# A change to a kernel

A Trainium2 kernel in raw Bass. Each change is traced through the code before it is run; then its result is given, and at the end why.

## The inputs

From the reference program:

~~~python
kernel_name = 'mk_gnn_preln_d1_gnn_r8_5a9f36'
_drawn_inputs = setup_inputs
def setup_inputs(seed: int=0):
    np.random.seed(seed)
    _w = jnp.asarray
    def _rec_inputs():
        import jax
        import jax.numpy as jnp
        _gk = jax.random.key(seed)
        x = -0.000202 + 1 * jax.random.normal(jax.random.fold_in(_gk, 1), (6250, 64), jnp.float32)
        src = jax.random.randint(jax.random.fold_in(_gk, 2), (200000,), 0, 6250, jnp.int32)
        dst = jax.random.randint(jax.random.fold_in(_gk, 3), (200000,), 0, 6250, jnp.int32)
        _o = jnp.argsort(dst, stable=True)
        src = src[_o]
        dst = dst[_o]
        return (x, src, dst)
    x, src, dst = _rec_inputs()
    def _L0_gnn_setup():
        import jax, jax.numpy as jnp
        import numpy as np
        N_NODES = 12500
        N_EDGES = 200000
        D = 64
        def _ngcf_conv(x, W1, W2, src, dst, n_nodes):
            ones = jnp.ones(src.shape[0], dtype=x.dtype)
            deg_out = jnp.clip(jax.ops.segment_sum(ones, src, num_segments=n_nodes), 1.0)
            deg_in = jnp.clip(jax.ops.segment_sum(ones, dst, num_segments=n_nodes), 1.0)
            norm = jax.lax.rsqrt(deg_out[src] * deg_in[dst])
            h_src = x[src]
            h_dst = x[dst]
            msg = (h_src @ W1 + h_src * h_dst @ W2) * norm[:, None]
            agg = jax.ops.segment_sum(msg, dst, num_segments=n_nodes)
            return x @ W1 + agg
        key = jax.random.key(seed)
        ks = jax.random.split(key, 8)
        s = 1.0 / np.sqrt(D)
        return {'x': jax.random.normal(ks[0], (N_NODES, D), dtype=jnp.float32), 'edge_src': jax.random.randint(ks[1], (N_EDGES,), 0, N_NODES, dtype=jnp.int32), 'edge_dst': jax.random.randint(ks[2], (N_EDGES,), 0, N_NODES, dtype=jnp.int32), 'W1_1': jax.random.normal(ks[3], (D, D), dtype=jnp.float32) * s, 'W2_1': jax.random.normal(ks[4], (D, D), dtype=jnp.float32) * s, 'W1_2': jax.random.normal(ks[5], (D, D), dtype=jnp.float32) * s, 'W2_2': jax.random.normal(ks[6], (D, D), dtype=jnp.float32) * s}
    _L0_gnn_all = _L0_gnn_setup()
    _L0_gnn_in = {k: v for k, v in _L0_gnn_all.items() if k in ('W1_1', 'W2_1', 'W1_2', 'W2_2')}
    del _L0_gnn_all
    return {'x': x, 'src': src, 'dst': dst, 'L0_gnn_W1_1': _L0_gnn_in['W1_1'], 'L0_gnn_W2_1': _L0_gnn_in['W2_1'], 'L0_gnn_W1_2': _L0_gnn_in['W1_2'], 'L0_gnn_W2_2': _L0_gnn_in['W2_2']}
def setup_inputs(seed=0):
    import zlib
    import numpy as np
    out = dict(_drawn_inputs(seed))
    spreads = {}
    factors = {}
    for name, (base, spread) in spreads.items():
        noise = np.random.default_rng([zlib.crc32(name.encode()), seed]).standard_normal(out[name].shape)
        drawn = base * np.exp(spread * noise) if base else spread * noise
        out[name] = jnp.asarray(drawn.astype(out[name].dtype))
    for name, factor in factors.items():
        out[name] = (out[name] * factor).astype(out[name].dtype)
    return out
~~~

## The kernel

This version passes the check below. Parts that the changes do not touch are left out, as marked.

~~~python
from contextlib import ExitStack
import numpy as np
import concourse.bass as bass
from concourse import mybir
ACT = mybir.ActivationFunctionType
ALU = mybir.AluOpType
AX = mybir.AxisListType
BF16 = mybir.dt.bfloat16
FP16 = mybir.dt.float16
FP8 = mybir.dt.float8e4
FP8E5 = mybir.dt.float8e5
F32 = mybir.dt.float32
I16 = mybir.dt.int16
I32 = mybir.dt.int32
U8 = mybir.dt.uint8
N, E, F = 6250, 200000, 64
T = 49
NP = T * 128
HC = 1584
D = 3
CH = T + 1
W = 2088
GW = 168
GD = GW * D
NG = 13
# ... lines 26 to 32 stand in the diff
CHUNKS = E // CHUNK
EP = 205056
FAR = 1 << 20
KM = 8192
A_ONE = 512.0
# ... lines 38 to 40 left out
UW = 24
BW = 8
UB = UW // BW
RES = NG - 1 - NB
# ... lines 45 to 50 left out
PARTS = ((3, 5), (5, 8), (8, 11), (11, 14), (14, 17), (0, 3))
NPART = len(PARTS)
def group_windows(g):
    return min(GW, W - g * GW)
def tiles_done(g):
    return T if g == NG - 1 else GD * (g + 1) // 128
def host_arrays(x, src, dst, w11, w21, w12, w22):
# ... lines 58 to 68 left out
    xt = np.zeros((F, NP), x.dtype)
# ... lines 70 to 76 left out
C_ID, C_Q = 0, 128
# ... lines 78 to 80 left out
def constants():
# ... lines 82 to 85 left out
    c[:, C_G:C_G + NG] = GD * np.arange(NG)
    return c
class Count:
    def __init__(self, sem):
        self.sem, self.n = sem, 0
    def up(self, instruction):
        instruction.then_inc(self.sem, 1)
        self.n += 1
        return self.n
SEQ = list(range(RES, NG - 1)) + list(range(RES)) + [NG - 1]
ORDER = [(1, g) for g in range(NG)] + [(2, g) for g in SEQ]
# ... lines 97 to 102 stand in the diff
SEGMENTS += [(tiles_done(g - 1), tiles_done(g)) for g in range(NG - 3, NG)]
NF1 = len(FIRST_PIECES)
NF2 = len(SEGMENTS)
def features_at(layer, t):
    pieces = FIRST_PIECES if layer == 1 else SEGMENTS
    return 1 + next(i for i, (a, b) in enumerate(pieces) if a <= t < b) + (NF1 if layer == 2 else 0)
def row_tiles(g):
    return (0 if g == 0 else tiles_done(g - 1)), tiles_done(g)
def out_n(g):
    return min(group_windows(g) * D, N - g * GD)
# ... lines 113 to 131 left out
def parts_for(g, k0, k1):
    last = g * GW + k1 * UW - 1
# ... lines 134 to 138 left out
def build(nc, sd, dl, lasts, srch, xr, xt, w, cst, out):
    ctx = ExitStack()
    def sb(name, shape, dt):
        return ctx.enter_context(nc.sbuf_tensor(name, shape, dt))
    def sem(name):
        return ctx.enter_context(nc.semaphore(name))
    def scratch(name, shape, dt):
        return nc.dram_tensor(name, shape, dt, kind="Internal").ap()
# ... lines 147 to 150 left out
    first_dram = scratch("first_dram", [WP, 1], I32)
# ... lines 152 to 156 left out
    H0_BANK = {len(H0_AT) + j: b for j, b in enumerate((6, 3, 4, 5, 2))}
    RING = 3
    C = sb("C", [128, C_END], F32)
    wt = sb("wt", [128, 2 * F], F32)
# ... lines 161 to 170 stand in the diff
    S = sb("S", [128, 4 * NP + 4 * CH * LAST], FP8)
    hT = S[:, 0:4 * NP].bitcast(F32)
    AL = S[:, 4 * NP:4 * NP + 4 * CH * LAST]
    OH_BYTES = 2 * UW * (128 + 2 * CH) + PIECE * R8 * 4 + 2 * 2 * UW * R8 * 2 + 12 * WP
    OH = sb("OH", [128, OH_BYTES], FP8)
    oh_at = [0]
    def take_oh(n, dt, size):
        v = OH[:, oh_at[0]:oh_at[0] + n * size].bitcast(dt)
        oh_at[0] += n * size
        assert oh_at[0] <= OH_BYTES
        return v
    oh_lo = take_oh(2 * UW * 64, I16, 2).rearrange("p (b x) -> p b x", b=2)
    oh_hi = take_oh(2 * UW * CH, BF16, 2).rearrange("p (b x) -> p b x", b=2)
# ... lines 184 to 193 stand in the diff
    rows = sb("rows", [128, T, F], F32)
    sm = sb("sm", [128, 1408], F32)
    i1 = sb("i1", [128, 2, WG], I32)
    row = sb("row", [1, 132], F32)
    xi = sb("xi", [128, 6], I32)
    sd8 = sb("sd8", [128, 2], I32)
    io = sb("io", [128, GD], FP16)
    ring = sb("ring", [128, RING, UB * CH], F32)
    xoh = sb("xoh", [128, 2, GD], FP16)
    xg = sb("xg", [128, 2, 2 * F], FP16)
# ... lines 204 to 231 left out
    def bank(b, n=1):
        return PS[:, 512 * b:512 * (b + n)]
# ... lines 234 to 253 left out
    part16 = lay(3 * PT3, I16, 2).rearrange("p (k x) -> p k x", k=3)
    part_q = lay(2 * PT3, BF16, 2).rearrange("p (k x) -> p k x", k=2)
    keys = AL[0:1, 0:4 * WP].bitcast(F32)
    idf = C[:, C_ID:C_ID + 128]
# ... lines 258 to 264 left out
    gs_16 = g_sd.bitcast(I16).rearrange("p (w n c) -> p w n c", n=XS, c=4)[:, :, 0:128, 0]
    s_last, s_cst, s_idf, s_w, s_x = (sem(f"s_{x}") for x in ("last", "cst", "idf", "w", "x"))
# ... lines 267 to 277 stand in the diff
    v_own, v_oh, v_tab, v_part, v_neg, v_diag = (sem(f"v_{x}") for x in ("own", "oh", "tab", "part", "neg", "diag"))
    v_idx = [sem(f"v_idx{i}") for i in range(2)]
    v_sub, v_var, v_rn, v_norm, v_idb = (sem(f"v_{x}") for x in ("sub", "var", "rn", "norm", "idb"))
    v_key, v_top, v_w8, v_e8, v_off, v_x8 = (sem(f"v_{x}") for x in ("key", "top", "w8", "e8", "off", "x8"))
    v_degi, v_dinv, v_dego, v_dro = (sem(f"v_{x}") for x in ("degi", "dinv", "dego", "dro"))
    v_rows, v_gq, v_xoh, v_t, v_m, v_u, v_o = (sem(f"v_{x}") for x in ("rows", "gq", "xoh", "t", "m", "u", "o"))
    v_gm, v_two, v_sc, v_chk, v_sort, v_bad, v_flag = (
        sem(f"v_{x}") for x in ("gm", "two", "sc", "chk", "sort", "bad", "flag"))
    a_in, a_part, a_chunk, a_below, a_v = (sem(f"a_{x}") for x in ("in", "part", "chunk", "below", "v"))
    a_sq, a_root, a_tr, a_h0, a_h, a_a, a_gq = (sem(f"a_{x}") for x in ("sq", "root", "tr", "h0", "h", "a", "gq"))
    a_y, a_e, a_g = (sem(f"a_{x}") for x in ("y", "e", "g"))
    p_tr, p_v, p_h0, p_a, p_h, p_l = (sem(f"p_{x}") for x in ("tr", "v", "h0", "a", "h", "l"))
    p_half, p_e, p_g, p_sc, p_flag = (sem(f"p_{x}") for x in ("half", "e", "g", "sc", "flag"))
    ended = sem("ended")
# ... lines 292 to 303 left out
    def sums(u):
        return (bank(UB * (u % 2), UB).rearrange("p (b x) -> p b x", b=UB)[:, :, 0:CH * (BW + 1)]
# ... lines 306 to 309 left out
    def acc(i):
        return bank(i % 3)
    def acc_nodes(i, p0, p1):
        return acc(i)[p0:p1, 0:D * group_windows(ORDER[i][1])].rearrange("p (j w) -> p w j", j=D)
    def by_window(x):
        return x.rearrange("p (w j) -> p w j", j=D)
# ... lines 316 to 336 stand in the diff
                        gqs[layer][:, t0:t1, :]).then_inc(signal, 16)
        def spill(g):
            e.wait_ge(a_a, LAST_OF[g] + 1)
            e.dma_start(a_dram[g], a_buf(g).bitcast(I32)).then_inc(s_aw[g % NB], 16)
        def reload(i, half):
            layer, g = ORDER[i + NB]
            e.wait_ge(p_half, 2 * i + half + 1)
# ... lines 344 to 346 left out
                else:
                    e.wait_ge(s_aw[g % NB], 64)
# ... lines 349 to 358 stand in the diff
        e.dma_start(C[:, 0:C_Q], cst[:, 0:C_Q]).then_inc(s_idf, 16)
        e.dma_start(wt[:, :], w).then_inc(s_w, 16)
# ... lines 361 to 373 left out
        e.dma_start(dinv_dram.rearrange("a (w q j) -> (a q) w j", w=WG, j=D),
                    r_i.rearrange("p (w j) -> p w j", j=D)).then_inc(s_dv, 16)
# ... lines 376 to 379 left out
                                  ap=[[1, 8], [0, 128 // 8], [1, 1]])).then_inc(s_key[4], 16)
        for g in MADE[6:9]:
# ... lines 382 to 389 stand in the diff
        e.dma_start(dst_i[:, 0:1564], bass.AP(tensor=dl.tensor, offset=0, ap=[[1563, 128], [1, 1564]])).then_inc(s_dst, 16)
        for i in range(NG):
# ... lines 392 to 418 stand in the diff
               allow_small_or_imprecise_dtypes=True).then_inc(g_cst, 1)
        e.iota(i8[:, 2 * R8:], [[1, R8]], base=0, channel_multiplier=0, allow_small_or_imprecise_dtypes=True).then_inc(g_cst, 1)
        e.iota(io[:, :].rearrange("p (j w) -> p j w", j=D), [[1, D], [D, GW]], base=0, channel_multiplier=0, allow_small_or_imprecise_dtypes=True).then_inc(g_cst, 1)
        def gather(k, p):
            table, to = ((dl, chunks), (sd, g_sd3))[k]
# ... lines 424 to 429 left out
            w0, w1 = PARTS[p]
# ... lines 431 to 450 left out
        e.wait_ge(s_gt[0], 16)
        e.indirect_dma_start(xg[:, 0, :], None, g_dram[0],
                             bass.IndirectOffsetOnAxis(ap=sd8[:, 0:1], axis=0)).then_inc(g_xg, 16)
        e.wait_ge(s_gt[2], 16)
        e.wait_ge(s_gt[1], 16)
        e.indirect_dma_start(xg[:, 1, :], None, g_dram[1],
                             bass.IndirectOffsetOnAxis(ap=sd8[:, 0:1], axis=0)).then_inc(g_xg, 16)
    def vector(e):
        own = Count(v_own)
        def then(instruction):
# ... lines 461 to 468 stand in the diff
            e.wait_ge(last, 1)
        def first_chunks():
# ... lines 471 to 476 left out
        def first_edges():
            w0, w1 = PARTS[0]
            w_ = slice(w0, w1)
            e.wait_ge(g_row[0][0], 16 * (w1 - w0))
# ... lines 481 to 494 left out
        def make_keys(p):
            w0, w1 = PARTS[p]
# ... lines 497 to 502 left out
            if p:
                e.wait_ge(a_part, 3 * p)
            own.up(e.tensor_scalar(part16[:, 0, 0:n * 128], s_, 4, 7, ALU.logical_shift_right, ALU.bitwise_and))
            own.up(e.tensor_scalar(part16[:, 1, 0:n * 128], s_, 7, None, ALU.logical_shift_right))
            e.tensor_scalar(part16[:, 2, 0:n * 128], s_, 1, 7, ALU.logical_shift_right, ALU.bitwise_and).then_inc(v_part, 1)
# ... lines 508 to 535 left out
        def low_factors(g, k0, k1):
            w0, n = g * GW + k0 * UW, (k1 - k0) * UW
            shape = [128, n, R8, 2]
# ... lines 539 to 544 left out
        def high_one_hots(u):
            g, k = UNITS[u]
            w0 = g * GW + k * UW
# ... lines 548 to 550 left out
            e.tensor_tensor(hi_unit(u)[:, :, 0:T, :],
                            il2.unsqueeze(1).to_broadcast([128, UW // 2, T, 2]),
                            hi_t[:, w0:w0 + UW].rearrange("p (w c) -> p w c", c=2).unsqueeze(2)
                            .to_broadcast([128, UW // 2, T, 2]), ALU.is_equal).then_inc(v_oh, 1)
        def low_one_hots(u, first):
            n0 = (UNITS[u][1] - first) * UW
            job = job_of(u)
            v0 = JOBS[job].index(u) * UW * R8
            e.wait_ge(a_v, job + 1)
            e.tensor_tensor(oh_lo[:, u % 2, :].rearrange("p (w a b c) -> p w a b c", a=R8, b=R8 // 2, c=2),
# ... lines 561 to 563 left out
                            .to_broadcast([128, UW, R8, R8 // 2, 2]), ALU.mult).then_inc(v_oh, 1)
# ... lines 565 to 579 left out
        def extra_windows():
# ... lines 581 to 584 left out
            e.tensor_scalar(w8, q8, 1.0 / D, 0.25, ALU.mult, ALU.add).then_inc(v_w8, 1)
        def extra_edges():
# ... lines 587 to 590 left out
            then(e.tensor_scalar(late, rel8, float(D), float(FAR), ALU.is_ge, ALU.mult))
            own.up(e.tensor_copy(lo8, lo8i))
            own.up(e.tensor_copy(hi8, hi8i))
            own.up(e.tensor_scalar(ok8, rel8, float(D), None, ALU.is_lt))
            then(e.tensor_tensor(dst8, sd8[:, 1:2], late, ALU.add))
# ... lines 596 to 607 stand in the diff
        first_chunks()
        e.tensor_scalar(negative_q, q3, -1.0, None, ALU.mult).then_inc(v_neg, 1)
        next_chunks(1)
        e.wait_ge(s_x, 16)
        norm_mean(0)
        first_edges()
        norm_mean(1)
        next_chunks(2)
# ... lines 616 to 631 stand in the diff
        for u in range(NU):
            g, k = UNITS[u]
            for p in range(1, NPART):
# ... lines 635 to 682 left out
        def scaled_rows(i):
            t0, t1 = FIRST_PIECES[i]
# ... lines 685 to 687 left out
        def low_half(layer, i):
            t0, t1 = (FIRST_PIECES if layer == 1 else SEGMENTS)[i]
            e.wait_ge(a_gq, i + 1 + (NF1 if layer == 2 else 0))
            e.scalar_tensor_tensor(gqs[layer][:, t0:t1, F:2 * F], rows[:, t0:t1, :], G1S if layer == 1 else s2,
                                   gqs[layer][:, t0:t1, 0:F], ALU.mult, ALU.subtract).then_inc(v_gq, 1)
        def extra_one_hot(i):
            g = ORDER[i][1]
# ... lines 695 to 701 stand in the diff
                            io[:, :].rearrange("p (j w) -> p j w", j=D)[:, :, 0:n // D], off8[:, g:g + 1], 1.0 / A_ONE,
                            ALU.is_equal, ALU.mult).then_inc(v_xoh, 1)
        def check_entries(g):
            n = 4 * group_windows(g)
# ... lines 706 to 713 left out
        def scale(i):
            layer, g = ORDER[i]
            n, b = group_windows(g) * D, i % 2
            h, T_, U_ = hT[:, g * GD:g * GD + n], Yt[:, b, 0:n], Ut[:, b, 0:n]
# ... lines 718 to 726 stand in the diff
            if i == 0:
                e.wait_ge(a_h0, 13)
            if i == NG:
                e.wait_ge(a_e, NG)
            e.tensor_tensor(U_[0:F], T_[0:F], h[0:F], ALU.add).then_inc(v_u, 1)
            e.tensor_tensor(U_[F:128], T_[0:F], h[0:F], ALU.mult).then_inc(v_u, 1)
# ... lines 733 to 740 left out
        def second_scale():
            unit_ = float(1 << 23)
            e.wait_ge(p_sc, 1)
            then(e.tensor_reduce(rf[:, 0:1], bank(6)[0:1, 0:128], AX.X, ALU.max))
# ... lines 745 to 749 left out
            e.tensor_copy(s2, bank(6)[:, 128:129]).then_inc(v_sc, 1)
            e.tensor_copy(inv, bank(6)[:, 129:130]).then_inc(v_sc, 1)
# ... lines 752 to 760 stand in the diff
            e.wait_ge(v_sort, 1)
            own.up(e.tensor_reduce(worst, checks, AX.X, ALU.max))
# ... lines 763 to 820 left out
    def scalar(e):
        def square(k):
            t0, t1 = HALVES[k]
            e.wait_ge(v_sub, k + 1)
            e.activation(xsq[:, t0:t1, :], xc[:, t0:t1, :], ACT.Square).then_inc(a_sq, 1)
        def square_root(v, n):
            e.activation(tmp[:, 0:n], v, ACT.Sqrt).then_inc(a_root, 1)
        def chunk_signs(p):
            w0, w1 = PARTS[p]
# ... lines 830 to 833 left out
            for j in range(w0, w1):
                made = e.activation(signs[:, j - w0, 0:CHUNKS], l_i, ACT.Sign, bias=near_q[:, j:j + 1], accum_out=below[0][:, j:j + 1])
            made.then_inc(a_chunk, 1)
        def edge_signs(p):
            w0, w1 = PARTS[p]
# ... lines 839 to 844 left out
            e.wait_ge(g_row[0][p], 16 * (w1 - w0))
            for j in range(w0, w1):
                made = e.activation(signs[:, j - w0, :], chunks[:, slot(p, j), :], ACT.Sign, bias=near_q[:, j:j + 1], accum_out=below[1][:, j:j + 1])
            made.then_inc(a_below, 1)
        def key_inputs(p):
            w0, w1 = PARTS[p]
# ... lines 851 to 858 left out
            e.activation(s16[:, 0:n * 128].rearrange("p (w n) -> p w n", n=128), gs_16[:, s0:s0 + n, :], ACT.Copy)
            for j in range(n):
                made = e.activation(rel[:, j * XS:(j + 1) * XS], gs[:, s0 + j, :, 1], ACT.Relu, bias=negative_q[:, w0 + j:w0 + j + 1])
            made.then_inc(a_in, 1)
        def key_parts(p):
            w0, w1 = PARTS[p]
            n = (w1 - w0) * 128
            e.wait_ge(v_part, p + 1)
# ... lines 867 to 874 stand in the diff
            from_ = bank(6).bitcast(BF16)
            e.wait_ge(p_tr, p + 1)
            e.activation(hi_t[:, w0 * 128:w1 * 128], from_[:, 512:512 + n], ACT.Copy).then_inc(a_tr, 1)
# ... lines 878 to 888 stand in the diff
            e.wait_ge(p_h0, job + 1)
            e.activation(hT[0:F, t0 * 128:(t0 + n) * 128], bank(H0_BANK.get(job, 6))[0:F, 0:n * 128], ACT.Copy).then_inc(a_h0, 1)
        def evict(u):
# ... lines 892 to 895 left out
            e.activation(ring[:, u % RING, :].rearrange("p (b s) -> p b s", b=UB), sums(u)[:, :, BW, :], ACT.Copy,
                         scale=BYTE).then_inc(a_h, 1)
            if k == 0 and stores_before(g):
                e.wait_ge(s_aw[g % NB], 16 * stores_before(g))
            e.activation(a_words(g)[:, :, k * UW:(k + 1) * UW].rearrange("p s (b w) -> p b s w", b=UB),
                         sums(u)[:, :, 0:BW, :].rearrange("p b x s -> p b s x"), ACT.Copy, scale=BYTE).then_inc(a_a, 1)
# ... lines 902 to 935 left out
        def high_half(layer, i):
# ... lines 937 to 942 left out
            e.activation(gqs[layer][:, t0:t1, 0:F], rows[:, t0:t1, :], ACT.Copy,
                         scale=G1S if layer == 1 else s2).then_inc(a_gq, 1)
        def second_part(i):
# ... lines 946 to 950 left out
            e.activation(by_window(Yt[0:F, b, 0:n]), acc_nodes(i, F, 128), ACT.Copy,
                         scale=A_ONE / G1S if layer == 1 else inv[F:128]).then_inc(a_y, 1)
        def relu(g):
            n = group_windows(g) * D
            e.wait_ge(p_e, g + 1)
            e.activation(hT[0:F, g * GD:g * GD + n], proj(g)[0:F, 0:n], ACT.Relu).then_inc(a_e, 1)
# ... lines 957 to 1000 left out
    def tensor(e):
        def table_transposes(p):
            n = PARTS[p][1] - PARTS[p][0]
            to = bank(6).bitcast(BF16)
            if p:
                e.wait_ge(a_tr, 2 * p)
                e.wait_ge(a_v, jobs_by(KEYS_AT[p]))
            else:
                e.wait_ge(v_idb, 1)
            e.wait_ge(a_part, 3 * p + 1)
            for k in range(2):
                for j in range(n):
                    made = e.transpose(to[:, 512 * k + 128 * j:512 * k + 128 * (j + 1)], part_q[:, k, 128 * j:128 * (j + 1)], idb[:, :])
            made.then_inc(p_tr, 1)
        def spread_weights(job):
            u = JOBS[job][0] - 2
            parts = parts_for(*(UNITS[JOBS[job][-1]][0], UNITS[JOBS[job][-1]][1], UNITS[JOBS[job][-1]][1] + 1))
# ... lines 1018 to 1024 stand in the diff
            if u > H0_AT[0]:
                e.wait_ge(a_h0, len([x for x in H0_AT if x <= u]))
            pieces = runs(job)
# ... lines 1028 to 1042 stand in the diff
            if job == 0:
                e.wait_ge(v_norm, 2)
                e.wait_ge(a_tr, 2 * NPART)
            elif H0_BANK.get(job, 6) == 6:
                e.wait_ge(a_h0, job)
            if job in H0_BANK:
                e.wait_ge(a_v, NJ)
                e.wait_ge(a_a, NU if H0_BANK[job] < 3 else NU - 1)
            else:
                e.wait_ge(a_v, jobs_by(H0_AT[job]))
            for j in range(min(4, T - t0)):
                made = e.transpose(bank(H0_BANK.get(job, 6))[0:F, j * 128:(j + 1) * 128], rows[:, t0 + j, :], idf)
            made.then_inc(p_h0, 1)
        def extra_sources():
            e.wait_ge(v_x8, 2)
            e.matmul(bank(7)[:, 0:T], lhsT=x_lo, rhs=x_hi, start=False, stop=False,
                     skip_group_check=True).then_inc(p_h, 1)
        def count_sources(u):
            e.wait_ge(a_h, u + 1)
            e.matmul(bank(7)[:, 0:UB * CH], lhsT=idf, rhs=ring[:, u % RING, :], start=u == 0, stop=u == NU - 1,
                     skip_group_check=True).then_inc(p_h, 1)
        def windows(u):
# ... lines 1065 to 1068 left out
            for j in range(UW):
                x = j % BW
                to = sums(u)[:, j // BW, x::BW - x, :]
                made = e.matmul(to, lhsT=oh_lo[:, u % 2, j * 64:(j + 1) * 64].bitcast(FP8E5),
                                rhs=hi[:, j // 2, :, j % 2].unsqueeze(1).to_broadcast([128, 2, CH]),
                                start=x == 0, stop=x == BW - 1, skip_group_check=True)
            made.then_inc(p_a, 1)
# ... lines 1076 to 1078 left out
        for u in range(NU):
# ... lines 1080 to 1084 left out
            if u in H0_AT:
                h0_transposes(H0_AT.index(u))
            if u == 1:
                e.wait_ge(s_idf, 16)
            windows(u)
            if u:
                count_sources(u - 1)
        extra_sources()
# ... lines 1093 to 1098 stand in the diff
            if a == 0:
                if i == 0:
                    e.wait_ge(a_a, NU)
                if i >= 3:
                    e.wait_ge(v_t, i - 2)
            for s in range(a, b):
                for half in range(2):
                    if s == ROWS[half][0]:
                        if layer == 1 and NB <= g < NG - 1:
                            e.wait_ge(s_ar[g % NB][half], 16 * (g // NB))
                        if layer == 2 and g < RES:
                            e.wait_ge(s_ar[g % NB][half], 16 * (RES // NB + g // NB + 1))
                piece = features_at(layer, s)
                if i in (0, NG) and (s == 0 or features_at(layer, s - 1) != piece):
                    e.wait_ge(v_gq, piece)
                made = e.matmul(acc(i)[:, 0:n], lhsT=gqs[layer][:, s, :], rhs=a_bytes(g, s), start=s == 0, stop=False)
                if s in (HALVES[0][1] - 1, T - 1):
                    made.then_inc(p_half, 1)
# ... lines 1117 to 1135 left out
        def transpose_rows(g):
# ... lines 1137 to 1140 left out
            for t in range(t0, t1):
                made = e.transpose(bank(5)[:, (t - t0) * F:(t - t0 + 1) * F], hT[0:F, t * 128:(t + 1) * 128],
                                   C[0:F, C_ID:C_ID + F])
            made.then_inc(p_g, 1)
        def largest():
            e.wait_ge(v_gm, 1)
            e.transpose(bank(6)[0:1, 0:128], gm, idf).then_inc(p_sc, 1)
# ... lines 1148 to 1155 stand in the diff
        aggregate_extra(1)
        aggregate(2, 8, 26)
        project(0)
        aggregate(2, 26, 38)
        project(1)
        aggregate(2, 38, T)
        aggregate_extra(2)
        aggregate(3, 0, 4)
        transpose_rows(0)
        aggregate(3, 4, 14)
# ... lines 1166 to 1208 left out
        for i in range(NG + 3, 2 * NG - 1):
            aggregate(i, 0, 24)
            if i == NG + 6:
                e.wait_ge(v_bad, 1)
                e.matmul(bank(7)[0:1, 0:2], lhsT=bad[:, 2:3], rhs=bad[:, 0:4:3], start=True, stop=True).then_inc(p_flag, 1)
# ... lines 1214 to 1220 left out
    s_slow, s_back, z_v, z_sub, z_sq, z_var, z_root, z_deg = (
        sem(x) for x in ("s_slow", "s_back", "z_v", "z_sub", "z_sq", "z_var", "z_root", "z_deg"))
    z_near, z_uv, z_done, z_src = sem("z_near"), sem("z_uv"), sem("z_done"), sem("z_src")
    s_feat, s_edge, s_xout = sem("s_feat"), sem("s_edge"), sem("s_xout")
    t_vg, t_vp, t_pv, t_vv = (sem(x) for x in ("t_vg", "t_vp", "t_pv", "t_vv"))
    g_msg = [sem(f"g_msg{i}") for i in range(2)]
# ... lines 1227 to 1245 left out
    NF = PT * FB
# ... lines 1247 to 1251 left out
    def slow_sync(e):
# ... lines 1253 to 1255 left out
        for layer in (1, 2):
# ... lines 1257 to 1259 left out
        e.dma_start(xout, xt).then_inc(s_xout, 16)
# ... lines 1261 to 1264 left out
        for layer in (1, 2):
# ... lines 1266 to 1270 left out
    def slow_scalar(e):
        for k, (t0, t1) in enumerate(HALVES):
            e.wait_ge(z_sub, k + 1)
            e.activation(xsq_s[:, t0:t1, :], xc[:, t0:t1, :], ACT.Square).then_inc(z_sq, 1)
# ... lines 1275 to 1280 left out
    def slow_tensor(e):
        def sums_of(start, stop):
            for b in range(T // PT):
                made = e.matmul(bank(b)[:, 0:NF], lhsT=soh, rhs=near[:, b * NF:(b + 1) * NF], start=start, stop=stop)
            return made
        e.wait_ge(z_src, 1)
        e.matmul(bank(0)[:, 0:T], lhsT=soh, rhs=shi, start=True, stop=False).then_inc(t_pv, 1)
        with e.Fori(0, HC) as c:
            take(e, t_vp, 2)
            e.matmul(bank(0)[:, 0:T], lhsT=soh, rhs=shi, start=False, stop=False).then_inc(t_pv, 1)
        take(e, t_vp)
        e.matmul(bank(0)[:, 0:T], lhsT=soh, rhs=shi, start=False, stop=True).then_inc(t_pv, 1)
        for layer in (1, 2):
# ... lines 1294 to 1302 left out
            with e.Fori(0, T) as t:
                take(e, t_vp)
                e.transpose(bank(7)[:, 0:128], uvc, idf).then_inc(t_pv, 1)
# ... lines 1306 to 1309 left out
    def slow_vector(e):
        def then(instruction):
            instruction.then_inc(t_vv, 1)
            take(e, t_vv)
# ... lines 1314 to 1342 left out
        with e.Fori(0, HC) as c:
            e.tensor_scalar(soh, il[:, :], dlo[:, bass.ds(c, 1)], None, ALU.is_equal).then_inc(t_vp, 1)
            e.tensor_scalar(shi, il[:, 0:T], dhi[:, bass.ds(c, 1)], None, ALU.is_equal).then_inc(t_vp, 1)
# ... lines 1346 to 1348 left out
        e.tensor_scalar(deg_o, bank(0)[:, 0:T], 1.0, None, ALU.max).then_inc(z_deg, 1)
# ... lines 1350 to 1355 left out
        for layer in (1, 2):
# ... lines 1357 to 1363 left out
            with e.Fori(0, HC) as c:
                e.tensor_copy(cidx, sidx[:, bass.ds(c, 1)]).then_inc(t_vg, 1)
                e.tensor_scalar(soh, il[:, :], dlo[:, bass.ds(c, 1)], None, ALU.is_equal).then_inc(t_vp, 1)
                e.tensor_scalar(shi, il[:, 0:T], dhi[:, bass.ds(c, 1)], None, ALU.is_equal).then_inc(t_vv, 1)
                take(e, t_vv)
                e.wait_ge(g_msg[layer - 1], c * 16 + 16)
                e.tensor_tensor(near3, msg.unsqueeze(1).to_broadcast([128, T, FB]),
                                shi.unsqueeze(2).to_broadcast([128, T, FB]), ALU.mult).then_inc(t_vp, 1)
# ... lines 1372 to 1374 left out
            for b in range(T // PT):
                e.tensor_copy(agg[:, b * NF:(b + 1) * NF], bank(b)[:, 0:NF]).then_inc(t_vv, 1)
# ... lines 1377 to 1387 left out
            with e.Fori(0, T) as t:
                e.tensor_copy(uvc, uv[:, bass.ds(t, 1), :].rearrange("p a f -> p (a f)")).then_inc(t_vp, 1)
                take(e, t_pv)
                e.tensor_copy(uvt, bank(7)[:, 0:128]).then_inc(t_vp, 1)
                take(e, t_pv)
                if layer == 1:
                    to = rows[:, bass.ds(t, 1), :].rearrange("p a f -> p (a f)")
                    e.tensor_scalar(to, layer_out(1), 0.0, None, ALU.max).then_inc(t_vp, 1)
                else:
                    to = xout[:, bass.ds(t * 128, 128)]
# ... lines 1398 to 1409 stand in the diff
    with ctx, nc.Block() as block:
        @block.vector
        def _(e):
            both_ways(e, vector, slow_vector)
        @block.scalar
        def _(e):
            both_ways(e, scalar, slow_scalar)
        @block.tensor
        def _(e):
            both_ways(e, tensor, slow_tensor)
        @block.gpsimd
        def _(e):
# ... lines 1422 to 1428 stand in the diff
    nc = _bacc.Bacc("TRN2", target_bir_lowering=False, num_devices=1)
    arrays = host_arrays(x, src, dst, L0_gnn_W1_1, L0_gnn_W2_1, L0_gnn_W1_2, L0_gnn_W2_2)
    arrays = {f"in_{k}_dram": v for k, v in arrays.items()}
    args = [nc.dram_tensor(k, v.shape, mybir.dt.from_np(v.dtype), kind="ExternalInput").ap() for k, v in arrays.items()]
# ... lines 1433 to 1436 left out
~~~

## The check

Each version is built for the chip and then run in the instruction-level simulator with its race detector on. The run must end, and the outputs must be finite and agree with the reference within bounds. A version can fail by a data race, a semaphore race, a deadlock, NaN or inf, wrong values, a read of memory that it has not written, or a refusal by the build. The simulator fills memory that was never written with NaN and refuses most reads of bytes that still belong to an earlier tile.

## Change 1, to the kernel above

~~~diff
--- before.py
+++ after.py
@@ -26,7 +26,7 @@
 WG = 17
 WP = WG * 128
 R8 = 8
-BIG = 32768.0
+BIG = 131072.0
 BYTE = 256.0
 SLOTS, XS = 128, 144
 CHUNK = 500
@@ -97,6 +97,7 @@
 AT = {x: i for i, x in enumerate(ORDER)}
 KNOWN = tiles_done(NG - 4)
 ROWS = ((0, 25), (25, CH))
+ND, NX = 4, 6
 HALVES = ((0, 25), (25, T))
 FIRST_PIECES = [(0, 2), (2, 8), (8, 16), (16, 28), (28, T)]
 SEGMENTS = [(t, min(t + 8, KNOWN)) for t in range(0, KNOWN, 8)]
@@ -161,10 +162,11 @@
     il = sb("il", [128, 128], BF16)
     i8 = sb("i8", [128, 3 * R8], BF16)
     ih = sb("ih", [128, 2 * T], BF16)
-    idb, idn = (sb(x, [128, 128], BF16) for x in ("idb", "idn"))
-    diag_k = sb("diag_k", [128, 128 * R8], BF16)
-    ones_r = sb("ones_r", [1, 128], BF16)
-    square_r = sb("square_r", [1, R8], BF16)
+    idb = sb("idb", [128, 128], BF16)
+    diag_1, diag_2 = (sb(x, [128, 128 * R8], BF16) for x in ("diag_1", "diag_2"))
+    powers = sb("powers", [128, 2 * R8], I16)
+    ip = sb("ip", [128, 1], F32)
+    minus_big = sb("minus_big", [128, 1], F32)
     AW = 4 * CH * GW
     AB = sb("AB", [128, NB * AW], FP8)
     LAST = group_windows(NG - 1)
@@ -184,10 +186,12 @@
     u_lo = take_oh(PIECE * R8 * 2, BF16, 2)
     v_lo = take_oh(2 * 2 * UW * R8, BF16, 2).rearrange("p (j x) -> p j x", j=2)
     a_t = take_oh(2 * WP, BF16, 2)
-    hi_t, b_q, b2_q, val_q = (take_oh(WP, BF16, 2) for _ in range(4))
+    hi_t, p1_q, p2_q, val_q = (take_oh(WP, BF16, 2) for _ in range(4))
     oh_at[0] = 0
     gqs = {i: take_oh(T * 2 * F, FP16, 2).rearrange("p (t f) -> p t f", f=2 * F) for i in (1, 2)}
-    dinv, Yt, Ut, xo = (take_oh(2 * GD, F32, 4).rearrange("p (b d) -> p b d", b=2) for _ in range(4))
+    dinv = take_oh(ND * GD, F32, 4).rearrange("p (b d) -> p b d", b=ND)
+    Yt, Ut = (take_oh(2 * GD, F32, 4).rearrange("p (b d) -> p b d", b=2) for _ in range(2))
+    xo = OH[:, 0:NX * 4 * GD].bitcast(F32).rearrange("p (b d) -> p b d", b=NX)
     g2_bytes = OH[:, T * 4 * F:2 * T * 4 * F]
     dst_i = g2_bytes[:, 0:4 * HC].bitcast(I32)
     not_sorted = g2_bytes[:, 4 * HC:6 * HC].bitcast(BF16)
@@ -267,11 +271,11 @@
     s_dst, s_dv = sem("s_dst"), sem("s_dv")
     s_key = [sem(f"s_key{i}") for i in range(5)]
     s_gt = [sem(f"s_gt{i}") for i in range(3)]
-    s_dinv = [sem(f"s_dinv{i}") for i in range(2)]
-    s_xt = [sem(f"s_xt{i}") for i in range(2)]
+    s_dinv = [sem(f"s_dinv{i}") for i in range(ND)]
+    s_xt = [sem(f"s_xt{i}") for i in range(NX)]
     s_aw = [sem(f"s_aw{i}") for i in range(NB)]
     s_ar = [[sem(f"s_ar{i}{h}") for h in range(2)] for i in range(NB)]
-    s_out = [sem(f"s_out{i}") for i in range(2)]
+    s_out = [sem(f"s_out{i}") for i in range(NX)]
     g_cst, g_xg = sem("g_cst"), sem("g_xg")
     g_row = [[sem(f"g_row{i}{j}") for j in range(NPART)] for i in range(2)]
     g_x8 = [sem(f"g_x8{i}") for i in range(2)]
@@ -316,21 +320,24 @@
     def proj(i):
         return bank(3 + i % 2)
     def sync(e):
-        def load_group(i):
+        def load_roots(i):
             layer, g = ORDER[i]
-            n, b = group_windows(g) * D, i % 2
+            n, b = group_windows(g) * D, i % ND
             if i == 0:
                 e.wait_ge(s_dv, 16)
                 e.wait_ge(v_oh, 2 * NU)
-            if i >= 2:
-                e.wait_ge(v_m, i - 1)
+            if i >= ND:
+                e.wait_ge(v_m, i - ND + 1)
             e.dma_start(dinv[0:F, b, 0:n], dinv_dram[:, g * GD:g * GD + n].to_broadcast([F, n])).then_inc(s_dinv[b], 16)
-            if layer == 2:
-                k = i - NG
-                if k >= 2:
-                    e.wait_ge(s_out[k % 2], 16 * (k // 2))
-                mo = out_n(g)
-                e.dma_start(xo[0:F, b, 0:mo], xt[:, g * GD:g * GD + mo]).then_inc(s_xt[b], 16)
+        def load_input(k):
+            g, b = SEQ[k], k % NX
+            if k == 0:
+                e.wait_ge(s_gt[0], 16)
+                e.wait_ge(p_half, 2 * NG)
+            if k >= NX:
+                e.wait_ge(s_out[b], 16 * (k // NX))
+            mo = out_n(g)
+            e.dma_start(xo[0:F, b, 0:mo], xt[:, g * GD:g * GD + mo]).then_inc(s_xt[b], 16)
         def keep_features(layer, t0, t1, signal):
             e.wait_ge(v_gq, features_at(layer, t1 - 1))
             e.dma_start(g_dram[layer - 1].rearrange("(t p) f -> p t f", p=128)[:, t0:t1, :],
@@ -349,10 +356,9 @@
             c_ = slice(GW * ROWS[half][0], GW * ROWS[half][1])
             e.dma_start(a_buf(g).bitcast(I32)[:, c_], a_dram[g][:, c_]).then_inc(s_ar[g % NB][half], 16)
         def store(g):
-            i = AT[2, g]
-            b, k, mo = i % 2, i - NG, out_n(g)
+            k, mo = SEQ.index(g), out_n(g)
             e.wait_ge(v_o, k + 1)
-            e.dma_start(out[:, g * GD:g * GD + mo], xo[0:F, b, 0:mo]).then_inc(s_out[k % 2], 16)
+            e.dma_start(out[:, g * GD:g * GD + mo], xo[0:F, k % NX, 0:mo]).then_inc(s_out[k % NX], 16)
         e.dma_start(l_i, lasts.to_broadcast([128, CHUNKS])).then_inc(s_last, 16)
         e.dma_start(C[:, C_Q:C_END], cst[:, C_Q:C_END]).then_inc(s_cst, 16)
         e.dma_start(rows_flat, xr).then_inc(s_x, 16)
@@ -382,8 +388,8 @@
             spill(g)
         spill(0)
         spill(1)
-        load_group(0)
-        load_group(1)
+        for i in range(ND):
+            load_roots(i)
         spill(2)
         keep_features(1, 0, T, s_gt[0])
         e.wait_ge(p_a, NU)
@@ -392,27 +398,36 @@
             if i + NB < NG - 1:
                 reload(i, 0)
                 reload(i, 1)
-            if i + 2 < NG:
-                load_group(i + 2)
+            if i < NG - 2:
+                load_roots(i + ND)
         keep_features(2, 0, tiles_done(NG - 2), s_gt[2])
+        load_roots(NG - 2 + ND)
         keep_features(2, tiles_done(NG - 2), T, s_gt[1])
-        load_group(NG)
-        load_group(NG + 1)
+        for k in range(NX - 1):
+            load_input(k)
+        load_roots(NG - 1 + ND)
         for i in range(NG):
             if i + NB < NG - 1:
                 reload(NG + i, 0)
             if i:
                 store(SEQ[i - 1])
-                if i + 1 < NG:
-                    load_group(NG + i + 1)
+                if i + ND < NG:
+                    load_roots(NG + i + ND)
+            if i + NX - 1 < NG:
+                load_input(i + NX - 1)
             if i + NB < NG - 1:
                 reload(NG + i, 1)
         store(SEQ[-1])
-        e.wait_ge(s_out[0], 16 * 7)
-        e.wait_ge(s_out[1], 16 * 6)
+    def stored(e):
+        for b in range(NX):
+            e.wait_ge(s_out[b], 16 * len(range(b, NG, NX)))
     def gpsimd(e):
         e.iota(il[:, :], [[1, 128]], base=0, channel_multiplier=0,
                allow_small_or_imprecise_dtypes=True).then_inc(g_cst, 1)
+        e.iota(ip[:, :], [[0, 1]], base=0, channel_multiplier=1, allow_small_or_imprecise_dtypes=True).then_inc(g_cst, 1)
+        for k in range(2):
+            e.iota(powers[:, k * R8:(k + 1) * R8], [[-128 * (k + 1), R8]], base=128 * (127 + 18 - k) - (k << 15),
+                   channel_multiplier=0).then_inc(g_cst, 1)
         e.iota(ih[:, :].rearrange("p (s c) -> p s c", c=2), [[1, T], [0, 2]], base=0, channel_multiplier=0,
                allow_small_or_imprecise_dtypes=True).then_inc(g_cst, 1)
         e.iota(i8[:, 0:2 * R8].rearrange("p (s c) -> p s c", c=2), [[1, R8], [0, 2]], base=0, channel_multiplier=0,
@@ -461,8 +476,9 @@
             e.wait_ge(v_own, own.up(instruction))
         def rsqrt(r, v, n, roots, last):
             s, u = tmp[:, 0:n], tmp[:, 64:64 + n]
+            then(e.reciprocal(r, v))
             e.wait_ge(a_root, roots)
-            then(e.reciprocal(r, s))
+            then(e.tensor_tensor(r, r, s, ALU.mult))
             then(e.tensor_tensor(u, r, r, ALU.mult))
             then(e.scalar_tensor_tensor(u, u, -0.5, v, ALU.mult, ALU.mult))
             e.scalar_tensor_tensor(r, u, 1.5, r, ALU.add, ALU.mult).then_inc(last, 1)
@@ -596,12 +612,21 @@
             e.tensor_tensor(off8, dst8.to_broadcast([128, NG]), C[:, C_G:C_G + NG], ALU.subtract).then_inc(v_off, 1)
             e.tensor_scalar(x_lo, il[:, :], lo8, None, ALU.is_equal).then_inc(v_x8, 1)
             e.tensor_scalar(x_hi, il[:, 0:T], hi8, ok8, ALU.is_equal, ALU.mult).then_inc(v_x8, 1)
-        e.wait_ge(g_cst, 4)
+        def spread_tables():
+            e.tensor_scalar(idb[:, :], il[:, :], ip[:, :], None, ALU.is_equal).then_inc(v_idb, 1)
+            e.memset(minus_big[:, :], -BIG).then_inc(v_diag, 1)
+            for k, to in enumerate((diag_1, diag_2)):
+                e.scalar_tensor_tensor(to[:, :].rearrange("p (w k) -> p w k", k=R8),
+                                       il[:, :].unsqueeze(2).to_broadcast([128, 128, R8]), ip[:, :],
+                                       powers[:, k * R8:(k + 1) * R8].bitcast(BF16).unsqueeze(1).to_broadcast([128, 128, R8]),
+                                       ALU.is_equal, ALU.mult).then_inc(v_diag, 1)
+        e.wait_ge(g_cst, 7)
         e.memset(oh_hi[:, 0, :].rearrange("p (w s c) -> p w s c", s=CH, c=2)[:, :, T, :], 1.0).then_inc(v_own, 1)
         own.n += 1
         e.memset(oh_hi[:, 1, :].rearrange("p (w s c) -> p w s c", s=CH, c=2)[:, :, T, :], 1.0).then_inc(v_own, 1)
         own.n += 1
         ones = own.n
+        spread_tables()
         e.wait_ge(s_last, 16)
         e.wait_ge(s_cst, 16)
         e.tensor_scalar(near_q, q3, -1.0, 0.5, ALU.mult, ALU.add).then_inc(v_neg, 1)
@@ -616,16 +641,7 @@
         next_chunks(3)
         norm_subtract(0)
         next_chunks(4)
-        e.wait_ge(s_idf, 16)
-        e.tensor_copy(idb[:, :], idf).then_inc(v_idb, 1)
-        e.tensor_scalar(idn[:, :], idf, -BIG, None, ALU.mult).then_inc(v_diag, 1)
         next_edges(1)
-        e.memset(ones_r[:, :], 1.0).then_inc(v_diag, 1)
-        e.scalar_tensor_tensor(square_r[:, :], i8[0:1, 2 * R8:], -BIG, i8[0:1, 2 * R8:], ALU.mult, ALU.mult).then_inc(v_diag, 1)
-        e.wait_ge(v_diag, 1)
-        e.scalar_tensor_tensor(diag_k[:, :].rearrange("p (w k) -> p w k", k=R8),
-                               idn[:, :].unsqueeze(2).to_broadcast([128, 128, R8]), -2.0,
-                               i8[:, 2 * R8:].unsqueeze(1).to_broadcast([128, 128, R8]), ALU.mult, ALU.mult).then_inc(v_diag, 1)
         make_keys(0)
         norm_subtract(1)
         factors = first = 0
@@ -695,7 +711,7 @@
             n = group_windows(g) * D
             if i == 0:
                 e.wait_ge(v_off, 1)
-                e.wait_ge(g_cst, 5)
+                e.wait_ge(g_cst, 8)
             if i >= 2:
                 e.wait_ge(p_l, i - 1)
             e.tensor_scalar(xoh[:, i % 2, 0:n].rearrange("p (j w) -> p j w", j=D),
@@ -718,9 +734,9 @@
             e.wait_ge(a_y, i + 1)
             e.scalar_tensor_tensor(by_window(T_[0:F]), acc_nodes(i, 0, F), A_ONE / G1S if layer == 1 else inv[0:F],
                                    by_window(T_[0:F]), ALU.mult, ALU.add).then_inc(v_t, 1)
-            e.wait_ge(s_dinv[b], 16 * (i // 2 + 1))
+            e.wait_ge(s_dinv[i % ND], 16 * (i // ND + 1))
             e.wait_ge(v_t, i + 1)
-            e.tensor_tensor(T_[0:F], T_[0:F], dinv[0:F, b, 0:n], ALU.mult).then_inc(v_m, 1)
+            e.tensor_tensor(T_[0:F], T_[0:F], dinv[0:F, i % ND, 0:n], ALU.mult).then_inc(v_m, 1)
             e.wait_ge(v_m, i + 1)
             if i >= 2:
                 e.wait_ge(p_e, i - 1)
@@ -752,9 +768,10 @@
             e.wait_ge(v_sc, 2)
         def add_input(g):
             i = AT[2, g]
-            b, k, mo = i % 2, i - NG, out_n(g)
+            k, mo = i - NG, out_n(g)
+            b = k % NX
             e.wait_ge(p_e, i + 1)
-            e.wait_ge(s_xt[b], 16 * (k // 2 + 1))
+            e.wait_ge(s_xt[b], 16 * (k // NX + 1))
             e.tensor_tensor(xo[0:F, b, 0:mo], proj(i)[0:F, 0:mo], xo[0:F, b, 0:mo], ALU.add).then_inc(v_o, 1)
         def flag_parts():
             e.wait_ge(v_chk, NG)
@@ -867,8 +884,9 @@
             if p:
                 e.wait_ge(p_tr, p)
             e.activation(part_q[:, :, 0:n], part16[:, 0:2, 0:n], ACT.Copy).then_inc(a_part, 1)
-            e.activation(b_q[:, w0 * 128:w1 * 128], part16[:, 2, 0:n], ACT.Copy).then_inc(a_part, 1)
-            e.activation(b2_q[:, w0 * 128:w1 * 128], part16[:, 2, 0:n], ACT.Square).then_inc(a_part, 1)
+            for k, to in enumerate((p1_q, p2_q)):
+                e.activation(to[:, w0 * 128:w1 * 128].bitcast(I16), part16[:, 2, 0:n], ACT.Copy,
+                             scale=128.0 * (k + 1), bias=128.0 * 127).then_inc(a_part, 1)
         def table_copies(p):
             w0, w1 = PARTS[p]
             n = (w1 - w0) * 128
@@ -878,11 +896,13 @@
             e.activation(a_t[:, 2 * w0 * 128:2 * w1 * 128].rearrange("p (w c) -> p w c", c=2),
                          from_[:, 0:n].unsqueeze(2).to_broadcast([128, n, 2]), ACT.Copy).then_inc(a_tr, 1)
         def spread(job):
+            if job == 0:
+                e.wait_ge(v_diag, 1)
             n = len(JOBS[job]) * UW * R8
             e.wait_ge(p_v, job + 1)
             if job >= 2:
                 e.wait_ge(v_oh, 2 * (JOBS[job - 2][-1] + 1))
-            e.activation(v_lo[:, job % 2, 0:n], bank(6)[:, 0:n], ACT.Relu).then_inc(a_v, 1)
+            e.activation(v_lo[:, job % 2, 0:n], bank(6)[:, 0:n], ACT.Relu, bias=minus_big[:, :]).then_inc(a_v, 1)
         def h0_copy(job):
             t0 = 4 * job
             n = min(4, T - t0)
@@ -1018,7 +1038,7 @@
             e.wait_ge(v_tab, parts)
             e.wait_ge(a_part, 3 * parts)
             if job == 0:
-                e.wait_ge(v_diag, 4)
+                e.wait_ge(v_diag, 3)
             else:
                 e.wait_ge(a_v, job)
             e.wait_ge(a_tr, 2 * max([1] + [p + 1 for p in range(1, NPART) if KEYS_AT[p] <= u]))
@@ -1028,15 +1048,11 @@
             for i, (tile, q0, n, at_) in enumerate(pieces):
                 to = bank(6)[:, at_ * R8:(at_ + n) * R8].rearrange("p (w k) -> p w k", k=R8)
                 t_ = slice(128 * tile, 128 * (tile + 1))
-                shape = [128, n, R8]
-                e.matmul(to, lhsT=val_q[:, t_], rhs=idb[:, q0:q0 + n].unsqueeze(2).to_broadcast(shape),
+                e.matmul(to, lhsT=val_q[:, t_], rhs=idb[:, q0:q0 + n].unsqueeze(2).to_broadcast([128, n, R8]),
                          start=i == 0, stop=False, skip_group_check=True)
-                e.matmul(to, lhsT=b2_q[:, t_], rhs=idn[:, q0:q0 + n].unsqueeze(2).to_broadcast(shape),
-                         start=False, stop=False, skip_group_check=True)
-                e.matmul(to, lhsT=b_q[:, t_], rhs=diag_k[:, q0 * R8:(q0 + n) * R8].rearrange("p (w k) -> p w k", k=R8),
-                         start=False, stop=False, skip_group_check=True)
-                made = e.matmul(to, lhsT=ones_r[:, :], rhs=square_r[:, :].unsqueeze(1).to_broadcast([1, n, R8]),
-                                start=False, stop=i == len(pieces) - 1, skip_group_check=True)
+                for table, diag in ((p1_q, diag_1), (p2_q, diag_2)):
+                    made = e.matmul(to, lhsT=table[:, t_], rhs=diag[:, q0 * R8:(q0 + n) * R8].rearrange("p (w k) -> p w k", k=R8),
+                                    start=False, stop=i == len(pieces) - 1 and table is p2_q, skip_group_check=True)
             made.then_inc(p_v, 1)
         def h0_transposes(job):
             t0 = 4 * job
@@ -1093,6 +1109,9 @@
         count_sources(NU - 1)
         for job in H0_BANK:
             h0_transposes(job)
+        def keep_on(n):
+            for _ in range(n):
+                e.matmul(bank(1), lhsT=idb[:, :], rhs=idb[:, :].unsqueeze(1).to_broadcast([128, 4, 128]), start=True, stop=True)
         def aggregate(i, a, b):
             layer, g = ORDER[i]
             n = group_windows(g) * D
@@ -1148,8 +1167,12 @@
         def scale_columns():
             e.wait_ge(v_two, 3)
             e.matmul(bank(6)[:, 128:130], lhsT=rf[:, 4:132], rhs=rf[:, 2:4], start=True, stop=True).then_inc(p_sc, 1)
-        aggregate(0, 0, T)
-        aggregate(1, 0, T)
+        keep_on(10)
+        for a, b in FIRST_PIECES[0:3]:
+            aggregate(0, a, b)
+            aggregate(1, a, b)
+        aggregate(0, FIRST_PIECES[3][0], T)
+        aggregate(1, FIRST_PIECES[3][0], T)
         e.wait_ge(a_h0, 13)
         aggregate(2, 0, 8)
         aggregate_extra(0)
@@ -1398,12 +1421,14 @@
                     e.tensor_tensor(to, layer_out(2), to, ALU.add).then_inc(t_vp, 1)
             e.drain().then_inc(z_done, 1)
             e.wait_ge(z_done, layer)
-    def both_ways(e, fast, slow):
+    def both_ways(e, fast, slow, last=None):
         fast(e)
         e.wait_ge(v_flag, 1)
         e.drain().then_inc(ended, 1)
         reg = e.alloc_register("flag")
         e.reg_load(reg, flag_i[0:1, 0:1])
+        if last:
+            last(e)
         with e.If_ne(reg, 0):
             e.wait_ge(ended, 5)
             slow(e)
@@ -1422,7 +1447,7 @@
             both_ways(e, gpsimd, slow_gpsimd)
         @block.sync
         def _(e):
-            both_ways(e, sync, slow_sync)
+            both_ways(e, sync, slow_sync, stored)
 def kernel(x, src, dst, L0_gnn_W1_1, L0_gnn_W2_1, L0_gnn_W1_2, L0_gnn_W2_2):
     import concourse.bacc as _bacc
     from concourse.bass_utils import run_bass_kernel_spmd as _run
~~~

### Trace

1. The hunks in the diff's order.
- `BIG` becomes 131072. `ND, NX = 4, 6` are added.
- `idn, diag_k, ones_r, square_r` go. `diag_1, diag_2, powers, ip, minus_big` come. `b_q, b2_q` become `p1_q, p2_q`.
- `dinv` gets 4 slots. `xo` gets 6 slots at `OH[:, 0:NX * 4 * GD]`, over `gqs[1]`. `s_dinv` has 4 semaphores, `s_xt` and `s_out` have 6 each.
- Sync: `load_group` splits into `load_roots` and `load_input`. `store` indexes by `k % NX`. The call schedule is rewritten, and the final waits move to `stored`.
- Gpsimd: three more iotas on `g_cst`.
- Vector: `rsqrt` starts with a reciprocal of `v`. `spread_tables` replaces the old table code, and the `g_cst` and `s_idf` waits change. `scale` and `add_input` use the new slots.
- Scalar: power tables by Copy with scale and bias, and `spread` with a bias.
- Tensor: three matmuls per piece instead of four, `v_diag` 3, `keep_on(10)` into bank 1, and aggregates 0 and 1 interleaved.
- `both_ways` takes `last`.

2. Spread arithmetic. Is the selection still exact? For b in 0..7, Copy gives the int16 words 128(127+b) and 128(127+2b), which are bf16 2^b and 4^b; the largest word is 18048. `powers` for k=0 is 128(145-j), or 2^(18-j). For k=1 it is 128(144-2j)-32768, or -2^(17-2j), and runs from -14336 to -16128. With d=b-j the sum is 2^17(2·2^d - 4^d). At d=0 that is 131072, which cancels against `minus_big`. At d=-1 the rest is -32768, the old smallest penalty; at d=1 it is -131072. At d=0 the intermediate is 2^18, with fp32 spacing 2^-5. The old b=k=7 intermediate of 49·32768 had spacing 1/8. This closes.

3. Producers. `ip`, `powers` and `il` precede the seventh `g_cst` increment: il, ip, two powers, ih, two i8 make 7, and io makes 8. The waits `e.wait_ge(g_cst, 7)` and `e.wait_ge(g_cst, 8)` agree with that. `v_diag` counts minus_big, diag_1, diag_2; scalar waits for 1 and tensor for 3. `v_idb` is waited for in `table_transposes(0)`. The removed vector wait on `s_idf` guarded a read of `idf` that is gone. Tensor still has `if u == 1: e.wait_ge(s_idf, 16)` before `count_sources(0)`. The position of H0_AT is left out.

4. `rsqrt`. Does `then(e.reciprocal(r, v))` read `v` before its vector write has landed? The old first instruction came after `e.wait_ge(a_root, roots)`, which implied `v`. The new one does not have that cover. The Trainium skill's VectorE page says that DRAIN does not make a same-engine read-after-write safe. The callers and the writer of `v` are in left-out lines, so this stays a possible race, not a shown one.

5. `keep_on`. Bank 1 was last used by `sums(86)`, banks 0 to 2, if NU = 2088/24 = 87. The last H0_BANK job uses bank 2 and so waits `a_a` for NU, so the scalar reads are over. The output is 512 fp32, one bank. `aggregate(1, ...)` later starts at s=0 on the same engine, and the Trainium skill's PSUM page has MATMULs completing in program order. This closes.

6. Interleaved aggregates. The pieces (0,2), (2,8), (8,16) run for groups 0 and 1, in banks 0 and 1. Neither crosses s=24 before the final calls `aggregate(0, 16, T)` and `aggregate(1, 16, T)`, so `p_half` still rises 1,2 for i=0 and 3,4 for i=1. Group 0 waits for each `v_gq` piece ahead of group 1. This closes.

7. Memory. `gqs` takes 2·49·128·2 = 25088 bytes. `dinv` takes 4·504·4 = 8064, and `Yt` with `Ut` another 8064: 41216 in all, the same as before. `xo` takes 12096 bytes, inside the 12544 of `gqs[1]`. `load_input(0)` waits `s_gt[0]` at 16 (the store of `gqs[1]`) and `p_half` at 26 (the layer 1 aggregates). The first `dinv` load waits `v_oh` at 2·NU, behind all readers of the tables. This closes on the printed lines.

8. The `load_roots` schedule, with NG=13 and ND=4. Is every index 0 to 25 issued exactly once?
- `for i in range(ND)` gives 0,1,2,3.
- In the layer 1 loop, `if i < NG - 2: load_roots(i + ND)` has i=0..10 and gives 4..14.
- `load_roots(NG - 2 + ND)` gives 15.
- `load_roots(NG - 1 + ND)` gives 16.
- In the layer 2 loop the call is nested under `if i:`, as `if i + ND < NG: load_roots(NG + i + ND)`. At i=0 it is skipped. At i=1 it gives 18, at i=4 it gives 21, at i=8 it gives 25.
Index 17 = NG + 0 + ND is never issued. The old schedule preloaded NG and NG+1 and began at NG+2 with i=1, so its nesting left no hole.

9. Consequence. Index 17 uses slot 17 % 4 = 1. `scale(17)` waits `e.wait_ge(s_dinv[i % ND], 16 * (i // ND + 1))`, which is `s_dinv[1] >= 80`. The loads on that semaphore are 1, 5, 9, 13, giving 64, then 21 and 25. Could load 21 supply the missing 16? `load_roots(21)` first does `e.wait_ge(v_m, i - ND + 1)`, which is `v_m >= 18`. The eighteenth `v_m` increment is the multiply in `scale(17)`, and it stands behind the wait for 80. Loads 18, 19 and 20 signal other semaphores. Vector and sync therefore wait on each other for ever. The whole printed sync tail contains no other `load_roots` call.

10. The input side, briefly. `for k in range(NX - 1)` gives 0..4, and `load_input(i + NX - 1)` for i=0..7 gives 5..12, outside the `if i:`. At i=1, `load_input(6)` waits `s_out[0]` at 16, raised by `store(SEQ[0])` just before it. `stored` waits for 3 stores in slot 0 and 2 in each other slot, 13 in all. This closes; the hole is only in the roots.

11. Weighing. The missing roots load for index 17 follows from literal constants and printed calls and holds on every schedule. The `rsqrt` read of step 4 could be reported earlier as a race, but its deciding lines are not printed. The forecast is a hang in layer 2, with vector at `s_dinv[1] >= 80` and sync reaching no further than `v_m >= 18`.

Verdict before the run: it deadlocks (chance of passing: 2 in 100).

### Result

The version deadlocked.

~~~text
DeadlockException: Deadlock detected!
simulate(): machine quiescent with 40 timeline(s) still parked — deadlock:
  core 0 I-1239: parked on SemWait { wait: SyncWait { sync_type: semaphore, id: 116, ant_name: Some("s_dinv1"), wait_mode: sem_ge_imm, wait_value: Some(80), wait_reg: None }, receive_overhead_ns: 11 }
  core 0 I-2529: parked on SemWait { wait: SyncWait { sync_type: semaphore, id: 213, ant_name: Some("p_l"), wait_mode: sem_ge_imm, wait_value: Some(19), wait_reg: None }, receive_overhead_ns: 4 }
  core 0 I-6636: parked on SemWait { wait: SyncWait { sync_type: semaphore, id: 184, ant_name: Some("v_u"), wait_mode: sem_ge_imm, wait_value: Some(36), wait_reg: None }, receive_overhead_ns: 29 }
~~~

## Trying a fix

Steps 8 and 9 found it: I-1239's `s_dinv1` wait for 80 is `scale(17)`. I-6636's `v_u` 36 is likely `project(17)`, and I-2529's `p_l` 19 likely `second_part(18)`, both downstream. The repair is to take the `load_roots` call out of `if i:`.

~~~diff
--- before.py
+++ after.py
@@ -412,6 +412,6 @@
             if i:
                 store(SEQ[i - 1])
-                if i + ND < NG:
-                    load_roots(NG + i + ND)
+            if i + ND < NG:
+                load_roots(NG + i + ND)
             if i + NX - 1 < NG:
                 load_input(i + NX - 1)
~~~

The layer 2 loop now issues 17 to 25, so each index from 0 to 25 is loaded once and `s_dinv[1]` reaches 80. At i=0 the new call waits for `v_m` at 14, which `scale(13)` gives with load 13 already issued. The second half of `reload(NG, 1)` now stands behind that wait, as later iterations do. The `rsqrt` read of step 4 or another fault behind the hang remains the main risk. Chance of passing: 82 in 100.

The patched version passed the check.

The pass confirms that issuing index 17 at i=0 cures the hang; the patched version was not run on a chip. All four `dinv` slots and the rest of the change are kept. The price is that `reload(NG, 1)`, which is itself the second half of that reload, and `load_input(5)` now stand behind the wait for `v_m` at 14, as the later calls stand behind theirs. The readings of `p_l` and `v_u` rested on left-out lines.

## Why change 1 failed

The deciding rule comes from the code: a semaphore wait needs increments that are actually issued, and issued by something that does not itself wait for the waiter. Before the change, `load_group(NG)` and `load_group(NG + 1)` ran ahead of the layer 2 loop, and its first guarded call, at i=1, issued NG + 2, so `if i:` left no hole. A chip would hang as well, because no instruction raises the semaphore to 80 ahead of that wait.

The trace in hindsight. The cause is the one forecast. Step 8 decided it by listing every `load_roots` index, and step 9 showed that load 21 cannot stand in for load 17. Both hold.

Step 4 rested on left-out lines: the callers of `rsqrt` and the writer of `v`. The patched version keeps the same early `reciprocal`, and its pass shows no race in the simulator, which settles nothing about a chip. Step 3 left the position of `H0_AT` open, and step 5 took `NU` as 87 conditionally; both places are unchanged in the patched version. The message does not print where sync is parked, so `v_m >= 18` is only the furthest point it could reach.

To carry over. When a change deepens a prefetch ring, list every index issued by the preload calls and by the guarded loop calls. Then, for each wait of the consumer, count the increments on that slot that can be issued before the wait is met, and look especially at the first loop trip that a guard such as `if i:` skips. A slot's total alone can mislead: with loads 21 and 25 it is 96 here, above the 80 that `scale(17)` waits for.
